# A change to a kernel

A Trainium2 kernel in Tile. Each change is traced through the code before it is run; then its result is given, and at the end why.

## The inputs

From the reference program:

~~~python
kernel_name = 'mk_adj_resnorm_d2_adj_1024_38a92d'
def setup_inputs(seed: int = 0):
    np.random.seed(seed)
    _w = jnp.asarray
    def _rec_inputs():
        import jax
        import jax.numpy as jnp
        _gk = jax.random.key(seed)
        x = -0.0003929 + 0.9999 * jax.random.normal(jax.random.fold_in(_gk, 1), (32, 512, 1024), jnp.float32)
        _w = (1.0 + jnp.arange(512, dtype=jnp.float32)) ** -0.5
        _w = _w / _w.mean()
        _pij = jnp.clip(0.0625 * _w[:, None] * _w[None, :], 0.0, 1.0)
        _a = jax.random.uniform(jax.random.fold_in(_gk, 2), (512, 512)) < _pij
        _a = jnp.logical_or(_a, jnp.swapaxes(_a, -1, -2))
        _a = jnp.logical_or(_a, jnp.eye(512, dtype=bool))
        _af = _a.astype(jnp.float32)
        _af = _af * jax.random.uniform(jax.random.fold_in(_gk, 3), (512, 512), jnp.float32, 0.05, 0.198159)
        adj = _af
        return x, adj
    x, adj = _rec_inputs()
    def _L0_gnn_setup():
        import jax, jax.numpy as jnp
        import numpy as np
        NEG_SLOPE = 0.01
        key = jax.random.key(seed)
        k1, k2, k3, k4, k5 = jax.random.split(key, 5)
        B, C, N, O = (32, 512, 1024, 512)
        x = jax.random.normal(k1, (B, C, N), dtype=jnp.float32)
        wq = jax.random.normal(k2, (C,), dtype=jnp.float32) * (1.0 / np.sqrt(C))
        wk = jax.random.normal(k3, (C,), dtype=jnp.float32) * (1.0 / np.sqrt(C))
        wm = jax.random.normal(k4, (O, C), dtype=jnp.float32) * (1.0 / np.sqrt(C))
        bm = jax.random.normal(k5, (O,), dtype=jnp.float32) * 0.01
        return {'x': x, 'wq': wq, 'wk': wk, 'wm': wm, 'bm': bm}
    _L0_gnn_all = _L0_gnn_setup()
    _L0_gnn_in = {k: v for k, v in _L0_gnn_all.items() if k in ('wq', 'wk', 'bm', )}
    del _L0_gnn_all
    def _L1_gnn_setup():
        import jax, jax.numpy as jnp
        import numpy as np
        DIM = 199
        K_HOP = 3
        def _khop_support(n, k):
            A = np.eye(n, dtype=np.float64)
            idx = np.arange(n)
            A[idx, (idx + 1) % n] = 1.0
            A[(idx + 1) % n, idx] = 1.0
            S = np.linalg.matrix_power(A, k)
            return (S > 0).astype(np.float32)
        key = jax.random.key(seed)
        kx, kk = jax.random.split(key)
        batch, n, f = (256, DIM, 1024)
        x = jax.random.normal(kx, (batch, n, f), dtype=jnp.float32)
        support = jnp.asarray(_khop_support(n, K_HOP))
        limit = float(np.sqrt(6.0 / (n + n)))
        kernel = jax.random.uniform(kk, (n, n), minval=-limit, maxval=limit, dtype=jnp.float32)
        bias = jnp.zeros((f,), dtype=jnp.float32)
        return {'x': x, 'support': support, 'kernel': kernel, 'bias': bias}
    _L1_gnn_all = _L1_gnn_setup()
    _L1_gnn_in = {k: v for k, v in _L1_gnn_all.items() if k in ('bias', )}
    del _L1_gnn_all
    return {
        "x": x,
        "adj": adj,
        "L0_gnn_wq": _L0_gnn_in["wq"],
        "L0_gnn_wk": _L0_gnn_in["wk"],
        "L0_gnn_bm": _L0_gnn_in["bm"],
        "L1_gnn_bias": _L1_gnn_in["bias"],
    }
~~~

## The kernel

This version passes the check below.

~~~python
from contextlib import ExitStack
import concourse.bass as bass
import concourse.tile as tile
from concourse import mybir
from concourse.masks import make_identity
from concourse._compat import with_exitstack
F32 = mybir.dt.float32
BF16 = mybir.dt.bfloat16
I8 = mybir.dt.int8
U32 = mybir.dt.uint32
AF = mybir.ActivationFunctionType
ALU = mybir.AluOpType
AX = mybir.AxisListType
NEG_SLOPE = 0.01
EPS = 1e-5
TINY = 2.0**-126
FAR = -1e30
@with_exitstack
def gat_gcn_resnorm_kernel(
    ctx: ExitStack,
    tc: tile.TileContext,
    x: bass.AP,
    adj: bass.AP,
    wq: bass.AP,
    wk: bass.AP,
    bm: bass.AP,
    bias: bass.AP,
    out: bass.AP,
):
    nc = tc.nc
    P = 128
    B, C, N = x.shape
    CT = C // P
    NT = N // P
    H = 512
    NH = N // H
    CE = C // 2 + 1
    ZW = C + 2
    G = P // 2
    RH = 60
    R = 2 * RH
    NB = N // R + 1
    LAST = N - (NB - 1) * R
    TL = 48
    NS = 2 * ((NB - 1) * RH + TL)
    const = ctx.enter_context(tc.tile_pool(name="const", bufs=1))
    xpool = ctx.enter_context(tc.tile_pool(name="xpool", bufs=12))
    tpool = ctx.enter_context(tc.tile_pool(name="tpool", bufs=2))
    gpool = ctx.enter_context(tc.tile_pool(name="gpool", bufs=1))
    ypool = ctx.enter_context(tc.tile_pool(name="ypool", bufs=4))
    vpool = ctx.enter_context(tc.tile_pool(name="vpool", bufs=4))
    junk = ctx.enter_context(tc.tile_pool(name="junk", bufs=1))
    small = ctx.enter_context(tc.tile_pool(name="small", bufs=3))
    ps_mm = ctx.enter_context(tc.tile_pool(name="ps_mm", bufs=3, space=bass.MemoryType.PSUM))
    ps_t = ctx.enter_context(tc.tile_pool(name="ps_t", bufs=1, space=bass.MemoryType.PSUM))
    dram = ctx.enter_context(tc.tile_pool(name="dram", bufs=1, space=bass.MemoryType.DRAM))
    ident = const.tile([P, P], F32, name="ident")
    make_identity(nc, ident)
    mhalf = const.tile([P, 1], F32, name="mhalf")
    nc.vector.memset(mhalf, -0.5)
    adj_sb = const.tile([P, CT, C], F32, name="adj_sb")
    nc.sync.dma_start(out=adj_sb, in_=adj.rearrange("(r p) c -> p r c", p=P))
    wq_sb = const.tile([P, CT], F32, name="wq_sb")
    nc.scalar.dma_start(out=wq_sb, in_=wq.rearrange("(t p) -> p t", p=P))
    wk_sb = const.tile([P, CT], F32, name="wk_sb")
    nc.scalar.dma_start(out=wk_sb, in_=wk.rearrange("(t p) -> p t", p=P))
    bm_sb = const.tile([P, CT], F32, name="bm_sb")
    nc.scalar.dma_start(out=bm_sb, in_=bm.rearrange("(t p) -> p t", p=P))
    bias_bc = const.tile([P, N], F32, name="bias_bc")
    nc.scalar.dma_start(out=bias_bc, in_=bias.partition_broadcast(P))
    tri = const.tile([P, 2, G], F32, name="tri")
    nc.vector.memset(tri, 1.0)
    for half in range(2):
        p0 = half * G
        nc.gpsimd.affine_select(
            out=tri[p0 : p0 + G, 0, :], in_=tri[p0 : p0 + G, 0, :], pattern=[[-2, G]],
            compare_op=ALU.is_ge, fill=0.0, base=half * RH, channel_multiplier=1,
        )
        nc.gpsimd.affine_select(
            out=tri[p0 : p0 + G, 1, :], in_=tri[p0 : p0 + G, 1, :], pattern=[[2, G]],
            compare_op=ALU.is_ge, fill=0.0, base=-2 - half * RH, channel_multiplier=-1,
        )
    nc.vector.memset(tri[:, :, 0:1], 1.0)
    for row, i in ((0, 0), (G, 1)):
        nc.vector.memset(tri[row : row + 1, i, :], 1.0)
        nc.vector.memset(tri[row : row + 1, 1 - i, :], 0.0)
    el = const.tile([P, 2], F32, name="el")
    nc.vector.memset(el[:, 0:1], 1.0)
    nc.vector.memset(el[:, 1:2], NEG_SLOPE)
    nc.vector.memset(el[0:1, :], 0.0)
    nc.vector.memset(el[G : G + 1, :], 0.0)
    nel = const.tile([P, 2], F32, name="nel")
    nc.vector.tensor_scalar(nel, el, -1.0, None, ALU.mult)
    first = const.tile([P, 2 * N - P], BF16, name="first")
    nc.vector.memset(first, TINY)
    nc.gpsimd.affine_select(
        out=first, in_=first, pattern=[[-1, 2 * N - P]], compare_op=ALU.is_ge,
        fill=0.0, base=N - P - 1, channel_multiplier=1,
    )
    zrow = const.tile([P, NT, ZW], F32, name="zrow")
    zs = const.tile([P, NB, ZW], F32, name="zs")
    nc.vector.memset(zs, 0.0)
    nc.vector.memset(zs[:, :, 0:1], FAR)
    nc.vector.memset(zs[:, :, C + 1 : ZW], 1.0)
    for row in (0, G):
        nc.vector.memset(zs[row : row + 1, :, C + 1 : ZW], 0.0)
    xs = {}
    def load(b, ct):
        xt = xpool.tile([P, N], F32, name=f"x_{b}_{ct}", tag="x")
        nc.sync.dma_start(out=xt, in_=x[b, ct * P : (ct + 1) * P, :])
        xs.setdefault(b, []).append(xt)
    for b in range(3):
        for ct in range(CT):
            load(b, ct)
    tdb = [dram.tile([3 * NS, ZW], F32, name=f"td{i}", tag=f"td{i}") for i in range(2)]
    for td in tdb:
        nc.sync.dma_start(
            out=td.rearrange("(s u) c -> s u c", u=3)[N:NS, 0, :], in_=zs[P + N - NS : P, 0, :]
        )
        odd = td.rearrange("(s w u) c -> s w (u c)", w=2, u=3)
        for r in range(0, NS // 2, P):
            n = min(P, NS // 2 - r)
            nc.sync.dma_start(
                out=odd[r : r + n, 1, ZW : 3 * ZW],
                in_=zs[0:n, 0:2, :].rearrange("p j c -> p (j c)"),
            )
    wmT = const.tile([P, CT, ZW], F32, name="wmT")
    for ct in range(CT):
        pt = ps_mm.tile([P, C], F32, name=f"pt_{ct}", tag="mm")
        for ot in range(CT):
            nc.tensor.transpose(
                pt[:, ot * P : (ot + 1) * P], adj_sb[:, ot, ct * P : (ct + 1) * P], ident
            )
        if ct % 2:
            nc.scalar.copy(wmT[:, ct, 1 : C + 1], pt)
        else:
            nc.vector.tensor_copy(wmT[:, ct, 1 : C + 1], pt)
    nc.vector.tensor_copy(wmT[:, :, 0], wq_sb)
    nc.vector.tensor_copy(wmT[:, :, C + 1], wk_sb)
    w1 = adj_sb
    nc.vector.tensor_tensor(w1, adj_sb, adj_sb, ALU.mult)
    for ct in range(CT):
        nc.vector.tensor_tensor(
            w1[:, ct, ct * P : (ct + 1) * P], w1[:, ct, ct * P : (ct + 1) * P], ident, ALU.add
        )
    info = {}
    ys = {}
    vs = {}
    ranks = {}
    due = {}
    gs = {}
    us = {}
    ops = {}
    zps = {}
    tabs = {}
    tds = {}
    mixes = {}
    bws = {}
    def project(b, nt, part):
        xb = xs[b]
        if part == 0:
            zps[b, nt] = ps_mm.tile([P, 2, H], F32, name=f"zp_{b}_{nt}", tag="mm")
        zp = zps[b, nt]
        for ct in range(part * CT // 2, (part + 1) * CT // 2):
            for h in range(2):
                nc.tensor.matmul(
                    zp[:, h, 0:CE],
                    xb[ct][:, nt * P : (nt + 1) * P],
                    wmT[:, ct, h * CE : (h + 1) * CE],
                    start=(ct == 0),
                    stop=(ct == CT - 1),
                )
        if part == 1:
            nc.scalar.copy(
                zrow[:, nt, :].rearrange("p (h c) -> p h c", h=2), zps.pop((b, nt))[:, :, 0:CE]
            )
    def spread(b):
        qb = ps_mm.tile([P, N], F32, name=f"qb_{b}", tag="mm")
        for nt in range(NT):
            nc.tensor.transpose(
                qb[:, nt * P : (nt + 1) * P], zrow[:, nt, 0:1].to_broadcast([P, P]), ident
            )
        qs = junk.tile([P, N], F32, name=f"qs_{b}", tag="qs")
        nc.scalar.copy(qs, qb)
        kc = small.tile([P, NT], F32, name=f"kc_{b}", tag="kc")
        nc.vector.tensor_copy(kc, zrow[:, :, C + 1])
        nc.vector.memset(zrow[:, :, C + 1], 1.0)
        td = tdb[b % 2]
        rank = small.tile([P, NT], F32, name=f"rank_{b}", tag="rank")
        ranki = small.tile([P, NT], U32, name=f"ranki_{b}", tag="ranki")
        sgn = small.tile([P, NT], F32, name=f"sgn_{b}", tag="sgn")
        qmax = small.tile([P, 1], F32, name=f"qmax_{b}", tag="qmax")
        bw = small.tile([P, 2], F32, name=f"bw_{b}", tag="bw")
        ranks[b] = (rank, ranki)
        tds[b] = td
        bws[b] = bw
        info[b] = (qs, kc, sgn, qmax)
    def place(b, nt):
        rank, ranki = ranks[b]
        qs = info[b][0]
        o = N - P - nt * P
        lt = junk.tile([P, N], I8, name=f"lt_{b}_{nt}", tag="lt")
        nc.vector.scalar_tensor_tensor(
            lt, qs, zrow[:, nt, 0:1], first[:, o : o + N],
            ALU.subtract, ALU.is_lt, accum_out=rank[:, nt : nt + 1],
        )
        nc.vector.tensor_scalar(ranki[:, nt : nt + 1], rank[:, nt : nt + 1], 3.0, None, ALU.mult)
    def send(b, nt):
        td, ranki = tds[b], ranks[b][1]
        sc = nc.gpsimd.indirect_dma_start(
            out=td[:, :],
            out_offset=bass.IndirectOffsetOnAxis(ap=ranki[:, nt : nt + 1], axis=0),
            in_=zrow[:, nt, :],
            in_offset=None,
            bounds_check=3 * N - 3,
            oob_is_err=False,
        )
        tc.declare_no_dep(sc.ins, group=f"sc_{b}", reason="ranks are distinct")
        tc.add_to_no_dep_group(f"sc_{b}", sc.ins)
    def order(b, nt):
        place(b, nt)
        send(b, nt)
    def top(b):
        qs, kc, sgn, qmax = info[b]
        nc.vector.tensor_reduce(qmax, qs, AX.X, ALU.max)
        nc.vector.tensor_scalar(bws[b], nel, qmax, None, ALU.mult)
    def count(b, nt):
        qs, kc, sgn, qmax = info[b]
        sg = junk.tile([P, N], I8, name=f"sg_{b}_{nt}", tag="sg")
        nc.scalar.activation(
            sg, qs, AF.Sign, bias=kc[:, nt : nt + 1], accum_out=sgn[:, nt : nt + 1]
        )
    def share(b):
        qs, kc, sgn, qmax = info[b]
        half = small.tile([P, NT], U32, name=f"half_{b}", tag="half")
        nc.vector.tensor_scalar(half, sgn, -0.25, 0.25 * N - 0.25, ALU.mult, ALU.add)
        idx = small.tile([P, NT], U32, name=f"idx_{b}", tag="idx")
        nc.vector.tensor_scalar(idx, half, 2.0, None, ALU.mult)
        t = small.tile([P, 2, NT], F32, name=f"tk_{b}", tag="tk")
        nc.vector.tensor_scalar(t[:, 0, :], kc, qmax, 0.0, ALU.add, ALU.min)
        nc.vector.tensor_scalar(t[:, 1, :], kc, qmax, 0.0, ALU.add, ALU.max)
        tl = small.tile([P, NT], F32, name=f"tl_{b}", tag="tl")
        nc.vector.scalar_tensor_tensor(tl, t[:, 0, :], NEG_SLOPE, t[:, 1, :], ALU.mult, ALU.add)
        ac = small.tile([P, NT, 3], F32, name=f"ac_{b}", tag="ac")
        nc.scalar.activation(ac[:, :, 1], t[:, 0, :], AF.Exp, scale=1.0 - NEG_SLOPE)
        nc.scalar.activation(ac[:, :, 2], t[:, 1, :], AF.Exp, scale=NEG_SLOPE - 1.0)
        info[b] = (idx, ac, kc, tl)
    def fetch(b):
        zd = tds[b].rearrange("(s u) c -> s u c", u=3)
        full = zd[0 : (NB - 1) * R, 0, :].rearrange("(j q p) c -> q p j c", q=2, p=RH)
        for half in range(2):
            r = (NB - 1) * R + half * RH
            n = min(RH, N - r)
            nc.sync.dma_start(
                out=zs[half * G + 1 : half * G + 1 + n, NB - 1, :], in_=zd[r : r + n, 0, :]
            )
        for j0, j1 in ((0, 2), (NB - 2, NB - 1), (2, NB - 2)):
            for half in range(2):
                nc.sync.dma_start(
                    out=zs[half * G + 1 : half * G + 1 + RH, j0:j1, :],
                    in_=full[half, :, j0:j1, :],
                )
    def weigh(b, part):
        bw = bws[b]
        if part == 0:
            w = small.tile([P, 2, NB], F32, name=f"w_{b}", tag="w")
            lt = junk.tile([P, 2, NB, G], F32, name=f"lw_{b}", tag="lw")
            tabs[b] = (lt, w)
        lt, w = tabs[b]
        some = ((NB - 2, NB), (0, 2)) if part == 0 else ((0, NB - 2), (2, NB))
        for i, (j0, j1) in enumerate(some):
            nc.scalar.activation(
                w[:, i, j0:j1], zs[:, j0:j1, 0], AF.Exp,
                bias=bw[:, i : i + 1], scale=el[:, i : i + 1],
            )
        for i, (j0, j1) in enumerate(some):
            nc.vector.tensor_tensor(
                lt[:, i, j0:j1],
                tri[:, i, :].unsqueeze(1).to_broadcast([P, j1 - j0, G]),
                w[:, i, j0:j1].unsqueeze(2).to_broadcast([P, j1 - j0, G]),
                ALU.mult,
            )
    def table(b, step):
        lt, td = tabs[b][0], tds[b].rearrange("(s w u) c -> s w u c", w=2, u=3)
        tp = ps_t.tile([P, 2, H], F32, name=f"tp_{b}_{step}", tag="t")
        js = (NB - 1 - step, step)
        for h in range(2):
            for i, j in enumerate(js):
                nc.tensor.matmul(
                    tp[i * G : (i + 1) * G, h, 0:CE], lt[:, i, j, :],
                    zs[:, j, h * CE : (h + 1) * CE], start=True, stop=True,
                )
        ts = tpool.tile([P, ZW], F32, name=f"ts_{b}_{step}", tag="ts")
        nc.scalar.copy(ts.rearrange("p (h c) -> p h c", h=2), tp[:, :, 0:CE])
        for i, j in enumerate(js):
            to = j - 1 + 2 * i
            if 0 <= to < NB and i == 0:
                nc.gpsimd.tensor_copy(zs[0:1, to, 1:ZW], ts[0:1, 1:ZW])
            elif 0 <= to < NB:
                nc.scalar.copy(zs[G : G + 1, to, 1:ZW], ts[G : G + 1, 1:ZW])
        for i, j in enumerate(js):
            n = RH if j < NB - 1 else TL
            nc.sync.dma_start(
                out=td[j * RH : j * RH + n, 0, 1 + i, :], in_=ts[i * G + 1 : i * G + 1 + n, :]
            )
    def pick(b, mt):
        idx = info[b][0]
        if mt == 0:
            gs[b] = gpool.tile([P, NT, 3 * ZW], F32, name=f"g_{b}", tag="g")
        nc.gpsimd.indirect_dma_start(
            out=gs[b][:, mt, :],
            out_offset=None,
            in_=tds[b].rearrange("(s u) c -> s (u c)", u=3),
            in_offset=bass.IndirectOffsetOnAxis(ap=idx[:, mt : mt + 1], axis=0),
            bounds_check=N,
            oob_is_err=False,
        )
    def shares(b, k0=0, k1=NT):
        idx, ac, kc, tl = info[b]
        if k0 == 0:
            g = gs.pop(b).rearrange("p k (u c) -> p k u c", u=3)
            ra = small.tile([P, NT, 3], F32, name=f"ra_{b}", tag="ra")
            mixes[b] = (g, ra)
        g, ra = mixes[b]
        n, ks = k1 - k0, slice(k0, k1)
        t = small.tile([P, NT], F32, name=f"s_{b}_{k0}", tag="s")[:, 0:n]
        den = small.tile([P, NT], F32, name=f"den_{b}_{k0}", tag="den")[:, 0:n]
        nc.vector.tensor_tensor(t, g[:, ks, 0, 0], kc[:, ks], ALU.add)
        nc.vector.scalar_tensor_tensor(t, t, NEG_SLOPE, t, ALU.mult, ALU.max)
        nc.vector.tensor_tensor(t, t, tl[:, ks], ALU.subtract)
        nc.scalar.activation(ac[:, ks, 0], t, AF.Exp)
        nc.vector.tensor_tensor(ra[:, ks], g[:, ks, :, C + 1], ac[:, ks], ALU.mult)
        nc.vector.tensor_reduce(den, ra[:, ks], AX.X, ALU.add)
        nc.vector.reciprocal(den, den)
        nc.vector.tensor_tensor(
            ra[:, ks], ac[:, ks], den.unsqueeze(2).to_broadcast([P, n, 3]), ALU.mult
        )
    def scale(b, some):
        g, ra = mixes[b]
        for k in some:
            u = g[:, k, 1, 1 : C + 1]
            nc.scalar.activation(u, u, AF.Copy, scale=ra[:, k, 1:2])
    def gain(b, some):
        g, ra = mixes[b]
        for k in some:
            u = g[:, k, 1, 1 : C + 1]
            for i in (2, 0):
                nc.vector.scalar_tensor_tensor(
                    u, g[:, k, i, 1 : C + 1], ra[:, k, i : i + 1], u, ALU.mult, ALU.add
                )
            us.setdefault(b, []).append(u)
    def stats(key, t):
        who = "_".join(str(i) for i in key)
        st = small.tile([P, NH, 6], F32, name=f"st_{who}", tag="st")
        for h in range(NH):
            nc.vector.bn_stats(st[:, h, :], t[:, h * H : (h + 1) * H])
        mv = small.tile([P, 2], F32, name=f"mv_{who}", tag="mv")
        nc.vector.bn_aggr(mv, st)
        due[key] = [t, mv]
    def root(*key):
        mv = due[key][1]
        rs = small.tile([P, 1], F32, name="rs_" + "_".join(str(i) for i in key), tag="rs")
        nc.gpsimd.tensor_scalar(rs, mv[:, 1:2], EPS, None, ALU.add)
        nc.gpsimd.tensor_tensor(rs, rs, mhalf, ALU.pow)
        due[key].append(rs)
    def shift(*key):
        t, mv, rs = due[key]
        nb = small.tile([P, 1], F32, name="nb_" + "_".join(str(i) for i in key), tag="nb")
        nc.vector.scalar_tensor_tensor(nb, mv[:, 0:1], -1.0, rs, ALU.mult, ALU.mult)
        due[key].append(nb)
    def apply(*key):
        t, mv, rs, nb = due.pop(key)
        nc.scalar.activation(t, t, AF.Identity, bias=nb, scale=rs)
    def turn(b, ot):
        ub = us[b]
        op = ps_mm.tile([P, N], F32, name=f"op_{b}_{ot}", tag="mm")
        for mt in range(NT):
            nc.tensor.transpose(
                op[:, mt * P : (mt + 1) * P], ub[mt][:, ot * P : (ot + 1) * P], ident
            )
        t = ypool.tile([P, N], F32, name=f"y_{b}_{ot}", tag="y")
        nc.scalar.activation(t, op, AF.Relu, bias=bm_sb[:, ot : ot + 1])
        ys.setdefault(b, []).append(t)
    def join(b, ot):
        if ot > 0:
            shift(0, b, ot - 1)
        t = ys[b][ot]
        nc.vector.tensor_tensor(t, t, xs[b][ot], ALU.add)
        stats((0, b, ot), t)
        if ot > 0:
            apply(0, b, ot - 1)
    def layer1(b, mt, h, cts=range(CT)):
        yt = ys[b]
        if (b, mt) not in ops:
            ops[b, mt] = ps_mm.tile([P, N], F32, name=f"o1_{b}_{mt}", tag="mm")
        for ct in cts:
            nc.tensor.matmul(
                ops[b, mt][:, h * H : (h + 1) * H],
                w1[:, ct, mt * P : (mt + 1) * P],
                yt[ct][:, h * H : (h + 1) * H],
                start=(ct == 0),
                stop=(ct == CT - 1),
            )
    def layer1g(b, mts, ct):
        for mt in mts:
            for h in range(NH):
                layer1(b, mt, h, (ct,))
    def stats1(b, mt):
        t = vpool.tile([P, N], F32, name=f"v_{b}_{mt}", tag="v")
        nc.vector.tensor_tensor(t, ops.pop((b, mt)), bias_bc, ALU.add)
        stats((1, b, mt), t)
        vs[b, mt] = t
    def store(b, mt):
        nc.sync.dma_start(out=out[b, mt * P : (mt + 1) * P, :], in_=vs.pop((b, mt)))
    def last(b, mt):
        op = ops.pop((b, mt))
        t = vpool.tile([P, N], F32, name=f"v_{b}_{mt}", tag="v")
        st = small.tile([P, NH, 6], F32, name=f"st_1_{b}_{mt}", tag="st")
        mv = small.tile([P, 2], F32, name=f"mv_1_{b}_{mt}", tag="mv")
        halves = [slice(h * H, (h + 1) * H) for h in range(NH)]
        for h, some in enumerate(halves):
            nc.vector.tensor_tensor(t[:, some], op[:, some], bias_bc[:, some], ALU.add)
            nc.vector.bn_stats(st[:, h, :], t[:, some])
            if h == 0:
                shift(1, b, mt - 1)
                apply(1, b, mt - 1)
                store(b, mt - 1)
        nc.vector.bn_aggr(mv, st)
        due[1, b, mt] = [t, mv]
        root(1, b, mt)
        shift(1, b, mt)
        t, mv, rs, nb = due.pop((1, b, mt))
        nc.scalar.activation(t[:, halves[0]], t[:, halves[0]], AF.Identity, bias=nb, scale=rs)
        nc.vector.tensor_scalar(
            t[:, halves[1]], t[:, halves[1]], rs, nb, ALU.mult, ALU.add
        )
        for some in halves:
            nc.sync.dma_start(out=out[b, mt * P : (mt + 1) * P, some], in_=t[:, some])
    def begin():
        for z in range(NT):
            project(0, z, 0)
            project(0, z, 1)
        spread(0)
        for nt in range(NT):
            order(0, nt)
        top(0)
        fetch(0)
        for z in range(NT):
            project(1, z, 0)
            project(1, z, 1)
            count(0, z)
        share(0)
        weigh(0, 0)
        weigh(0, 1)
        spread(1)
        for z in range(NT):
            project(2, z, 0)
            if 2 * z < NB:
                table(0, 2 * z)
            if z < NT // 2:
                order(1, 2 * z)
            project(2, z, 1)
            if 2 * z + 1 < NB:
                table(0, 2 * z + 1)
            if z < NT // 2:
                order(1, 2 * z + 1)
            if z == NT // 2:
                for mt in range(NT):
                    pick(0, mt)
                top(1)
                fetch(1)
            if z >= NT // 2:
                for nt in range(3 * z - 12, min(3 * z - 9, NT)):
                    count(1, nt)
        spread(2)
        share(1)
    def opening():
        place(2, 0)
        weigh(1, 0)
        place(2, 1)
        place(2, 2)
        table(1, 0)
        table(1, 1)
        weigh(1, 1)
        shares(0, 0, NT // 2)
        for k in range(NT // 2):
            scale(0, [k])
            gain(0, [k])
            if k % 2:
                table(1, 2 + k // 2)
        shares(0, NT // 2, NT)
        for k in range(NT // 2, NT):
            scale(0, [k])
            gain(0, [k])
            if k % 2:
                table(1, 2 + k // 2)
        for nt in range(3):
            send(2, nt)
        for ot in range(CT):
            turn(0, ot)
            if ot < NB - 6:
                table(1, 6 + ot)
            join(0, ot)
            root(0, 0, ot)
            load(3, ot)
        shift(0, 0, CT - 1)
        apply(0, 0, CT - 1)
        for mt in range(NT):
            pick(1, mt)
        for nt in range(3, NT):
            place(2, nt)
            send(2, nt)
        for nt in range(NT):
            count(2, nt)
        top(2)
        fetch(2)
        for ct in range(CT):
            layer1g(0, range(CT - 1), ct)
        for mt in range(CT - 1):
            stats1(0, mt)
            root(1, 0, mt)
        for ct in range(CT):
            layer1g(0, (CT - 1,), ct)
        shares(1, 0, NT // 2)
        scale(1, range(NT // 2))
        gain(1, range(NT // 2))
    def slot(s):
        new, mid, old = s + 2, s + 1, s - 1
        tz, oz = NT // 2, NT // 2 - 1
        for z in range(NT):
            step, ot = 2 * (z - tz), z - oz
            project(new, z, 0)
            if z == 0:
                for mt in range(CT - 1):
                    shift(1, old, mt)
                stats1(old, CT - 1)
            if step >= 0:
                table(mid, step)
            if ot == 0:
                turn(s, ot)
            if 0 < ot <= CT:
                root(0, s, ot - 1)
            project(new, z, 1)
            if z == 0:
                root(1, old, CT - 1)
                shares(s, NT // 2, NT)
                apply(1, old, 0)
            if z == 1:
                scale(s, (4, 5))
                gain(s, (4, 5))
                shift(1, old, CT - 1)
                apply(1, old, 1)
            if z == 2:
                weigh(mid, 0)
                weigh(mid, 1)
                scale(s, (6, 7))
                gain(s, (6, 7))
                apply(1, old, 2)
            if 0 < ot < CT:
                turn(s, ot)
            if step >= 0:
                table(mid, step + 1)
            if 0 <= ot < CT:
                join(s, ot)
            if z == 3:
                share(mid)
                apply(1, old, CT - 1)
            if ot == CT:
                shift(0, s, CT - 1)
                apply(0, s, CT - 1)
            if z < CT:
                store(old, z)
            if new + 1 < B and 0 < ot <= CT:
                load(new + 1, ot - 1)
        spread(new)
        layer1(s, 0, 0, range(0, CT // 2))
        table(mid, NB - 1)
        layer1(s, 0, 0, range(CT // 2, CT))
        for h in range(CT * NH):
            if h > 0:
                layer1(s, h // NH, h % NH)
            if h < 3:
                for nt in range(3 * h, min(3 * h + 3, NT)):
                    place(new, nt)
                    count(new, nt)
                    if h == 0:
                        send(new, nt)
            if h == 2:
                for mt in range(NT):
                    pick(mid, mt)
                for nt in range(3, NT):
                    send(new, nt)
                stats1(s, 0)
                root(1, s, 0)
                top(new)
                fetch(new)
            if h == 4:
                stats1(s, 1)
                root(1, s, 1)
            if h == 6:
                stats1(s, 2)
                root(1, s, 2)
                shares(mid, 0, NT // 2)
                scale(mid, range(NT // 2))
                gain(mid, range(NT // 2))
    def end():
        s, mid, old = B - 2, B - 1, B - 3
        for mt in range(CT - 1):
            shift(1, old, mt)
        stats1(old, CT - 1)
        root(1, old, CT - 1)
        shares(s, NT // 2, NT)
        for k in range(NT // 2, NT):
            scale(s, [k])
            gain(s, [k])
            if k % 2:
                apply(1, old, k // 2 - 2)
        weigh(mid, 0)
        shift(1, old, CT - 1)
        weigh(mid, 1)
        share(mid)
        for ot in range(CT):
            turn(s, ot)
            if ot > 0:
                table(mid, ot - 1)
            join(s, ot)
            root(0, s, ot)
            if ot < 2:
                apply(1, old, 2 + ot)
        for mt in range(CT):
            store(old, mt)
        shift(0, s, CT - 1)
        apply(0, s, CT - 1)
        step = CT - 1
        for ct in range(CT):
            for mt in range(CT - 1):
                layer1g(s, (mt,), ct)
                if mt < 2 and step < NB:
                    table(mid, step)
                    step += 1
        for mt in range(NT):
            pick(mid, mt)
        for mt in range(CT - 1):
            stats1(s, mt)
            root(1, s, mt)
        for ct in range(CT):
            layer1g(s, (CT - 1,), ct)
        for mt in range(CT - 1):
            shift(1, s, mt)
        stats1(s, CT - 1)
        root(1, s, CT - 1)
        for k0 in range(0, NT, 2):
            shares(mid, k0, k0 + 2)
            scale(mid, range(k0, k0 + 2))
            gain(mid, range(k0, k0 + 2))
            if k0 < 6:
                apply(1, s, k0 // 2)
        for ot in range(CT):
            turn(mid, ot)
            join(mid, ot)
            root(0, mid, ot)
        shift(0, mid, CT - 1)
        apply(0, mid, CT - 1)
        shift(1, s, CT - 1)
        apply(1, s, CT - 1)
        for mt in range(CT):
            store(s, mt)
        for ct in range(CT):
            layer1g(mid, range(CT - 1), ct)
        for ct in range(CT):
            layer1g(mid, (CT - 1,), ct)
        for mt in range(CT - 1):
            stats1(mid, mt)
            root(1, mid, mt)
            if mt > 0:
                shift(1, mid, mt - 1)
                apply(1, mid, mt - 1)
                store(mid, mt - 1)
        last(mid, CT - 1)
    with tc.manual_schedule():
        begin()
        opening()
        for s in range(1, B - 2):
            slot(s)
        end()
_INS = ["x", "adj", "L0_gnn_wq", "L0_gnn_wk", "L0_gnn_bm", "L1_gnn_bias"]
_OUTS = [((32, 512, 1024), "float32")]
def kernel(**inputs):
    import numpy as _np
    import concourse.bacc as _bacc
    import concourse.tile as _tile
    from concourse import mybir as _mybir
    from concourse.bass_utils import run_bass_kernel_spmd as _run
    nc = _bacc.Bacc("TRN2", target_bir_lowering=False, num_devices=1)
    arrays, args = {}, []
    for name in _INS:
        a = _np.ascontiguousarray(inputs[name])
        arrays[f"in_{name}_dram"] = a
        args.append(nc.dram_tensor(f"in_{name}_dram", a.shape, _mybir.dt.from_np(a.dtype), kind="ExternalInput").ap())
    for i, (shape, dtype) in enumerate(_OUTS):
        dt = _mybir.dt.from_np(_np.dtype(dtype))
        args.append(nc.dram_tensor(f"out_{i}_dram", shape, dt, kind="ExternalOutput").ap())
    with _tile.TileContext(nc) as tc:
        gat_gcn_resnorm_kernel(tc, *args)
    r = _run(nc, [arrays], core_ids=[0])
    got = tuple(r.results[0][f"out_{i}_dram"] for i in range(len(_OUTS)))
    return got[0]
~~~

## The check

Each version is built for the chip and then run in the instruction-level simulator with its race detector on. The run must end, and the outputs must be finite and agree with the reference within bounds. A version can fail by a data race, a semaphore race, a deadlock, NaN or inf, wrong values, a read of memory that it has not written, or a refusal by the build. The simulator fills memory that was never written with NaN and refuses most reads of bytes that still belong to an earlier tile. Tile gives a tile its slot at its first write; tiles of one tag take their slots in the order in which the code first writes them, while other ready work may be reordered; a deadlock over slots is found when the kernel is built.

## Change 1, to the kernel above

~~~diff
--- before.py
+++ after.py
@@ -174,14 +174,14 @@
             nc.scalar.copy(
                 zrow[:, nt, :].rearrange("p (h c) -> p h c", h=2), zps.pop((b, nt))[:, :, 0:CE]
             )
-    def spread(b):
+    def spread(b, copy=nc.scalar.copy):
         qb = ps_mm.tile([P, N], F32, name=f"qb_{b}", tag="mm")
         for nt in range(NT):
             nc.tensor.transpose(
                 qb[:, nt * P : (nt + 1) * P], zrow[:, nt, 0:1].to_broadcast([P, P]), ident
             )
         qs = junk.tile([P, N], F32, name=f"qs_{b}", tag="qs")
-        nc.scalar.copy(qs, qb)
+        copy(qs, qb)
         kc = small.tile([P, NT], F32, name=f"kc_{b}", tag="kc")
         nc.vector.tensor_copy(kc, zrow[:, :, C + 1])
         nc.vector.memset(zrow[:, :, C + 1], 1.0)
@@ -315,7 +315,7 @@
             bounds_check=N,
             oob_is_err=False,
         )
-    def shares(b, k0=0, k1=NT):
+    def own(b, k0=0, k1=NT):
         idx, ac, kc, tl = info[b]
         if k0 == 0:
             g = gs.pop(b).rearrange("p k (u c) -> p k u c", u=3)
@@ -324,17 +324,24 @@
         g, ra = mixes[b]
         n, ks = k1 - k0, slice(k0, k1)
         t = small.tile([P, NT], F32, name=f"s_{b}_{k0}", tag="s")[:, 0:n]
-        den = small.tile([P, NT], F32, name=f"den_{b}_{k0}", tag="den")[:, 0:n]
         nc.vector.tensor_tensor(t, g[:, ks, 0, 0], kc[:, ks], ALU.add)
         nc.vector.scalar_tensor_tensor(t, t, NEG_SLOPE, t, ALU.mult, ALU.max)
         nc.vector.tensor_tensor(t, t, tl[:, ks], ALU.subtract)
         nc.scalar.activation(ac[:, ks, 0], t, AF.Exp)
+    def norm(b, k0=0, k1=NT):
+        idx, ac, kc, tl = info[b]
+        g, ra = mixes[b]
+        n, ks = k1 - k0, slice(k0, k1)
+        den = small.tile([P, NT], F32, name=f"den_{b}_{k0}", tag="den")[:, 0:n]
         nc.vector.tensor_tensor(ra[:, ks], g[:, ks, :, C + 1], ac[:, ks], ALU.mult)
         nc.vector.tensor_reduce(den, ra[:, ks], AX.X, ALU.add)
         nc.vector.reciprocal(den, den)
         nc.vector.tensor_tensor(
             ra[:, ks], ac[:, ks], den.unsqueeze(2).to_broadcast([P, n, 3]), ALU.mult
         )
+    def shares(b, k0=0, k1=NT):
+        own(b, k0, k1)
+        norm(b, k0, k1)
     def scale(b, some):
         g, ra = mixes[b]
         for k in some:
@@ -368,9 +375,12 @@
         nb = small.tile([P, 1], F32, name="nb_" + "_".join(str(i) for i in key), tag="nb")
         nc.vector.scalar_tensor_tensor(nb, mv[:, 0:1], -1.0, rs, ALU.mult, ALU.mult)
         due[key].append(nb)
-    def apply(*key):
+    def apply(*key, by=None):
         t, mv, rs, nb = due.pop(key)
-        nc.scalar.activation(t, t, AF.Identity, bias=nb, scale=rs)
+        if by is None:
+            nc.scalar.activation(t, t, AF.Identity, bias=nb, scale=rs)
+        else:
+            by.tensor_scalar(t, t, rs, nb, ALU.mult, ALU.add)
     def turn(b, ot):
         ub = us[b]
         op = ps_mm.tile([P, N], F32, name=f"op_{b}_{ot}", tag="mm")
@@ -446,43 +456,50 @@
         top(0)
         fetch(0)
         for z in range(NT):
+            if z == NT - 2:
+                weigh(0, 0)
+            if z == NT - 1:
+                weigh(0, 1)
             project(1, z, 0)
+            if z == NT - 1:
+                table(0, 0)
             project(1, z, 1)
             count(0, z)
+        table(0, 1)
         share(0)
-        weigh(0, 0)
-        weigh(0, 1)
         spread(1)
         for z in range(NT):
+            step = 2 * z + 2
+            for nt in range(2 * z, 2 * z + 2):
+                if nt < NT:
+                    place(1, nt)
             project(2, z, 0)
-            if 2 * z < NB:
-                table(0, 2 * z)
+            if step < NB:
+                table(0, step)
             if z < NT // 2:
-                order(1, 2 * z)
+                send(1, 2 * z)
             project(2, z, 1)
-            if 2 * z + 1 < NB:
-                table(0, 2 * z + 1)
+            if step + 1 < NB:
+                table(0, step + 1)
             if z < NT // 2:
-                order(1, 2 * z + 1)
-            if z == NT // 2:
+                send(1, 2 * z + 1)
+            if z == NT // 2 - 1:
+                top(1)
+                fetch(1)
                 for mt in range(NT):
                     pick(0, mt)
-                top(1)
-                fetch(1)
-            if z >= NT // 2:
-                for nt in range(3 * z - 12, min(3 * z - 9, NT)):
+            if z >= NT // 2 - 1:
+                for nt in range(2 * z - 6, min(2 * z - 4, NT)):
                     count(1, nt)
+            if z == NT - 2:
+                weigh(1, 0)
+        weigh(1, 1)
+        table(1, 0)
+        share(1)
         spread(2)
-        share(1)
     def opening():
-        place(2, 0)
-        weigh(1, 0)
-        place(2, 1)
-        place(2, 2)
-        table(1, 0)
+        shares(0, 0, NT // 2)
         table(1, 1)
-        weigh(1, 1)
-        shares(0, 0, NT // 2)
         for k in range(NT // 2):
             scale(0, [k])
             gain(0, [k])
@@ -494,8 +511,6 @@
             gain(0, [k])
             if k % 2:
                 table(1, 2 + k // 2)
-        for nt in range(3):
-            send(2, nt)
         for ot in range(CT):
             turn(0, ot)
             if ot < NB - 6:
@@ -507,10 +522,8 @@
         apply(0, 0, CT - 1)
         for mt in range(NT):
             pick(1, mt)
-        for nt in range(3, NT):
-            place(2, nt)
-            send(2, nt)
         for nt in range(NT):
+            order(2, nt)
             count(2, nt)
         top(2)
         fetch(2)
@@ -536,8 +549,6 @@
                 stats1(old, CT - 1)
             if step >= 0:
                 table(mid, step)
-            if ot == 0:
-                turn(s, ot)
             if 0 < ot <= CT:
                 root(0, s, ot - 1)
             project(new, z, 1)
@@ -551,17 +562,18 @@
                 shift(1, old, CT - 1)
                 apply(1, old, 1)
             if z == 2:
-                weigh(mid, 0)
-                weigh(mid, 1)
                 scale(s, (6, 7))
                 gain(s, (6, 7))
+                weigh(mid, 0)
                 apply(1, old, 2)
-            if 0 < ot < CT:
+            if 0 <= ot < CT:
                 turn(s, ot)
             if step >= 0:
                 table(mid, step + 1)
             if 0 <= ot < CT:
                 join(s, ot)
+            if step == 0:
+                weigh(mid, 1)
             if z == 3:
                 share(mid)
                 apply(1, old, CT - 1)
@@ -572,7 +584,7 @@
                 store(old, z)
             if new + 1 < B and 0 < ot <= CT:
                 load(new + 1, ot - 1)
-        spread(new)
+        spread(new, nc.vector.tensor_copy)
         layer1(s, 0, 0, range(0, CT // 2))
         table(mid, NB - 1)
         layer1(s, 0, 0, range(CT // 2, CT))
@@ -607,35 +619,35 @@
         s, mid, old = B - 2, B - 1, B - 3
         for mt in range(CT - 1):
             shift(1, old, mt)
+        shares(s, NT // 2, NT)
+        scale(s, range(NT // 2, NT))
+        gain(s, range(NT // 2, NT))
+        for mt in range(CT - 1):
+            apply(1, old, mt)
+        weigh(mid, 0)
         stats1(old, CT - 1)
         root(1, old, CT - 1)
-        shares(s, NT // 2, NT)
-        for k in range(NT // 2, NT):
-            scale(s, [k])
-            gain(s, [k])
-            if k % 2:
-                apply(1, old, k // 2 - 2)
-        weigh(mid, 0)
-        shift(1, old, CT - 1)
-        weigh(mid, 1)
-        share(mid)
         for ot in range(CT):
             turn(s, ot)
-            if ot > 0:
-                table(mid, ot - 1)
+            if ot > 1:
+                table(mid, ot - 2)
+            if ot == 2:
+                weigh(mid, 1)
             join(s, ot)
             root(0, s, ot)
-            if ot < 2:
-                apply(1, old, 2 + ot)
+            if ot == 0:
+                shift(1, old, CT - 1)
+                apply(1, old, CT - 1, by=nc.vector)
+        share(mid)
+        shift(0, s, CT - 1)
+        apply(0, s, CT - 1)
         for mt in range(CT):
             store(old, mt)
-        shift(0, s, CT - 1)
-        apply(0, s, CT - 1)
-        step = CT - 1
+        step = 2
         for ct in range(CT):
             for mt in range(CT - 1):
                 layer1g(s, (mt,), ct)
-                if mt < 2 and step < NB:
+                if step < NB:
                     table(mid, step)
                     step += 1
         for mt in range(NT):
@@ -647,14 +659,19 @@
             layer1g(s, (CT - 1,), ct)
         for mt in range(CT - 1):
             shift(1, s, mt)
-        stats1(s, CT - 1)
-        root(1, s, CT - 1)
-        for k0 in range(0, NT, 2):
-            shares(mid, k0, k0 + 2)
+            apply(1, s, mt)
+        own(mid, 0, 2)
+        norm(mid, 0, 2)
+        scale(mid, range(0, 2))
+        for k0 in range(2, NT, 2):
+            own(mid, k0, k0 + 2)
+            if k0 == 2:
+                stats1(s, CT - 1)
+                root(1, s, CT - 1)
+            gain(mid, range(k0 - 2, k0))
+            norm(mid, k0, k0 + 2)
             scale(mid, range(k0, k0 + 2))
-            gain(mid, range(k0, k0 + 2))
-            if k0 < 6:
-                apply(1, s, k0 // 2)
+        gain(mid, range(NT - 2, NT))
         for ot in range(CT):
             turn(mid, ot)
             join(mid, ot)
@@ -667,8 +684,8 @@
             store(s, mt)
         for ct in range(CT):
             layer1g(mid, range(CT - 1), ct)
-        for ct in range(CT):
-            layer1g(mid, (CT - 1,), ct)
+        for h in range(NH):
+            layer1(mid, CT - 1, h)
         for mt in range(CT - 1):
             stats1(mid, mt)
             root(1, mid, mt)
~~~

### Trace

1. Hunks in order, with NT=8, CT=4, NB=9, RH=60, G=64.
- `spread` gains a `copy` argument (PSUM `qb` to SBUF `qs`).
- `shares` splits into `own` and `norm` (tags `s`, `den`, `ra`, `ac`).
- `apply` gains `by`.
- `begin`: `weigh(0,*)`, tables, `place`/`send`, `pick`, `fetch(1)`, `count(1,*)`, `weigh(1,*)`, `table(1,0)` and `share(1)` move (`zs`, `zrow`, `lw`, `td`, `qs`).
- `opening`: batch 1's head leaves; batch 2's `place`/`send` become `order`.
- `slot`: `turn(s,0)` later, `weigh(mid,1)` after `table(mid,1)`, `spread` by VectorE.
- `end`: `stats1(old,3)`, applies, `weigh`, `share` and tables move, the final gains are pipelined, and the last `layer1` runs half by half.

2. New `copy(qs, qb)` on VectorE: `qb` is [128,1024] fp32 in PSUM and `qs` is fp32 SBUF, one PSUM input. The Trainium skill's PSUM page allows VectorE to read PSUM. `place` compares `qs` with `zrow` exactly, so the copy must keep bits; fp32 to fp32 does. The default `nc.scalar.copy` is evaluated after `nc = tc.nc`. Old readers of `qs` (`place`, `count`, `top`) all stand in the preceding slot, so the single `qs` slot can free.

3. `own`/`norm`: is `ra` written before it is read? `own` only creates it at `k0 == 0`. `norm` writes `ra[:, ks]` by the product, then reduces, then writes the final shares. `ac[:, ks, 0]` comes from the Exp in `own`, parts 1 and 2 from `share`. Calling them back to back gives the old instruction sequence.

4. `by.tensor_scalar(t, t, rs, nb, ALU.mult, ALU.add)`: fp32 [128,1] scalars, SBUF data, the same formula as Identity with scale and bias. `nb` was just written on VectorE; the skill's VectorE page warns that such a [P,1] read is stale without a semaphore. Both are tile accesses under Tile, which records this read-after-write and emits the wait. Nothing is inside a critical section.

5. `begin`, first loop. z=6: `weigh(0,0)` makes `w` and `lt`, reading `zs[:, 7:9, 0]` and `zs[:, 0:2, 0]`. `fetch(0)` and `top(0)` precede it in code. z=7: `weigh(0,1)` fills i=0 j 0..6 and i=1 j 2..8. Then `project(1,7,0)`, `table(0,0)` with js=(8,0), `project(1,7,1)`. `zp_1_7` stays open in an `mm` slot while `tp` uses the separate `ps_t` banks, so its open accumulation groups share no bank with `tp`. `table(0,1)` follows the loop with js=(7,1).
Can ScalarE block itself? `weigh(0,0)` waits for `fetch(0)`, which waits for the sends of batch 0; those need `place(0,*)`, `zrow` and the first fills of `td0`, all issued earlier. No cycle.

6. Second loop, step=2z+2. z=0: tables 2,3; z=1: 4,5; z=2: 6,7; z=3: 8, and 9 fails `step + 1 < NB`. With 0 and 1 all nine run once, in carry order.
Is `zrow` of batch 1 overwritten before it is sent? z=0 places 0,1, sends 0, then `project(2,0,1)` writes `zrow[:,0]`, then sends 1. z=1 places 2,3, sends 2, then column 1 is rewritten, already sent. z=3 sends 6, rewrites 3, sends 7. z=4 and later only rewrite columns sent by z=3. The order closes the question.

7. At z=3: `top(1)`, `fetch(1)`, then `pick(0,*)`. `fetch(1)` reads `td1` after all eight sends of batch 1 and overwrites `zs` after `table(0,8)` read it. `pick(0)` reads `td0`, a different DRAM tile, after the table stores. `count(1,nt)`: `range(2z-6, min(2z-4, 8))` gives 0,1 / 2,3 / 4,5 / 6,7 at z=3..6 and is empty at z=7. All eight `sgn` columns exist before `share(1)`.
`weigh(1,0)` at z=6 takes the one `lw` slot, free since `table(0,8)`. `weigh(1,1)`, `table(1,0)`, `share(1)` follow, then `spread(2)`: batch 1's `qs` readers are over, `project(2,7,1)` is done.

8. `opening`: table 1, then 2,3 (k=1,3), 4,5 (k=5,7), then 6,7,8 for ot 0..2. Complete. `order(2,nt)` comes after `pick(1)`; `zrow` still holds batch 2, since `project(3,..)` begins in `slot(1)`. Sends go to `td0`, whose last reader is `pick(0)`, in `begin`; the no-dep group `sc_2` only covers the sends among themselves. `fetch(2)` comes after `table(1,8)`.

9. `slot`: part 0 of `weigh` must cover the two tables before part 1. Table 0 uses i=0 j=8 and i=1 j=0; table 1 uses j=7 and j=1. Part 0 fills (7,9) and (0,2), exactly those. z=4 runs tables 0 and 1, then `weigh(mid,1)`; z=5 begins table 2, needing j=6 and j=2 from part 1. Carries write `zs[..., 1:ZW]`, and `weigh` reads column 0, so the late exponentials see no altered input. `turn(s,0)` at z=3 follows gain(6,7) at z=2.

10. `end`, s=30, mid=31, old=29. Shares, gains, applies 0..2, `weigh(31,0)`, then `stats1(29,3)`. Does the held `o1_29_3` starve `turn`? It holds one of three `mm` slots and is freed by a VectorE instruction earlier than the first join. `root(1,29,3)` wants an `rs` slot while the three earlier ones have their applies already issued. `root(0,30,0)` also fits, and `apply(1,29,3, by=nc.vector)` then ends the last old one. From ot=1 each `join` retires the prior `rs`, `mv`, `nb`.
Tables: ot=2 gives 0 then part 1, ot=3 gives 1, then step 2..8 within twelve trips. `share(31)` precedes `pick(31,*)`, which needs `idx`. `g` has one slot; `turn(30,3)` is its last reader, before the picks.

11. Final pipeline: own/norm/scale 0,1; then k0=2: own 2,3, stats of (30,3), gain 0,1, norm, scale; likewise 4 and 6; last gain 6,7. `us[31]` is appended in order 0..7. Each gain follows its own scale and norm.
Does late `apply(1,s,3)` jam `rs`? During `root(0,31,ot)` the live ones are (1,30,3), the current one and at most one whose apply is already issued: three of three. Slots come from a free pool, so `root(0,31,2)` may take the slot of (0,31,0), and no cycle forms. The last `layer1(mid, 3, h)` runs ct 0..3 per half, each half its own bank with start at ct 0. Its PSUM slot waits on `stats1(31,0)`, which needs only earlier matmuls.

12. Space: no new tag and no larger tile. Weighing all: no fault found. The riskiest new access is `table(mid,0)` and `table(mid,1)` running before `weigh(mid,1)`, closed by `some = ((NB - 2, NB), (0, 2)) if part == 0`; next is the early rewrite of `zrow`, closed by `send(1, 2 * z)` ahead of `project(2, z, 1)`. The forecast is a pass, with the residual risk in slot waits across engines.

Verdict before the run: it passes the check (chance of passing: 91 in 100).

### Result

The version passed the check. It also gave the right result on a Trainium2 chip.

## Why change 1 passed

A near version deadlocked:

~~~text
DeadlockException: Deadlock detected!
Tile rs_0_30_0_17354 (needed by I-17355, InstTensorScalarPtr from kernel.py::370) is waiting for a slot of tag 'rs' of pool 'small' (bufs=3); all of that tag's slots are held by rs_1_29_0_17225, rs_1_29_1_17254, rs_1_29_2_17273.
If the tiles on a line above must be live at the same time, raise bufs= for their tag or give some of them another tag.
  line 719, in kernel: with _tile.TileContext(nc) as tc:
~~~

From that version to this one:

~~~diff
--- before.py
+++ after.py
@@ -618,10 +618,14 @@
     def end():
         s, mid, old = B - 2, B - 1, B - 3
+        for mt in range(CT - 1):
+            shift(1, old, mt)
         shares(s, NT // 2, NT)
         scale(s, range(NT // 2, NT))
         gain(s, range(NT // 2, NT))
+        for mt in range(CT - 1):
+            apply(1, old, mt)
         weigh(mid, 0)
-        for mt in range(CT - 1):
-            shift(1, old, mt)
+        stats1(old, CT - 1)
+        root(1, old, CT - 1)
         for ot in range(CT):
             turn(s, ot)
@@ -632,13 +636,10 @@
             join(s, ot)
             root(0, s, ot)
+            if ot == 0:
+                shift(1, old, CT - 1)
+                apply(1, old, CT - 1, by=nc.vector)
         share(mid)
         shift(0, s, CT - 1)
         apply(0, s, CT - 1)
-        stats1(old, CT - 1)
-        root(1, old, CT - 1)
-        for mt in range(CT - 1):
-            apply(1, old, mt, by=nc.vector)
-        shift(1, old, CT - 1)
-        apply(1, old, CT - 1, by=nc.vector)
         for mt in range(CT):
             store(old, mt)
~~~

The easiest place to break is tag `rs` of pool `small`, three slots, on entering `end()`. The last `slot` has already run `root(1, s, 0)`, `root(1, s, 1)` and `root(1, s, 2)` for batch 29, so all three slots are held until each `apply` reads its `rs`.

This version writes `shift(1, old, mt)` for three mt at the top and `apply(1, old, mt)` for three mt before `stats1(old, CT - 1)` and `root(1, old, CT - 1)`. The fourth old tile and then `root(0, s, 0)` therefore meet slots whose last readers stand earlier. At `ot == 0`, `apply(1, old, CT - 1, by=nc.vector)` ends the fourth. From ot=1 each `join` issues `apply(0, b, ot - 1)` before the next `root`.

The near version put those three applies after the turn loop. The message shows it: `rs_0_30_0_17354` waits while `rs_1_29_0_17225`, `rs_1_29_1_17254` and `rs_1_29_2_17273` hold every slot. Their last readers, the three applies on VectorE, came later in code than the waiting `root(0, s, 0)`. Before them in VectorE's order stood `shift(0, s, 0)` of the join at ot=1, which reads the very `rs` that `root(0, s, 0)` could not write. That closed the cycle, and nothing freed a slot. The rule, bufs=3 against live tiles of one tag, comes from the code and the message. The near version got no program; this one passed in the simulator and on a chip.

The trace in hindsight. The forecast was right. Step 10 decided it: it said that `root(1,29,3)` wants a slot "while the three earlier ones have their applies already issued", which is exactly what the near version lacked. Step 11 repeated the count for batch 31.

One false statement, in step 2: old readers of `qs` "all stand in the preceding slot". For `slot(1)`, the `qs` of batch 2 is read in `opening`, by `order(2, nt)`, `count(2, nt)` and `top(2)`; they still come before `spread(3)`.

Step 12 ranked the `weigh` halves and `zrow` as riskiest and left `rs` inside "slot waits across engines". The result settles that doubt for this order. No step rested on a left-out line.

To carry over. When a tail is reordered so that an `apply` moves relative to the next `root`, count the live tiles of each small tag at every new first write, including those left by the preceding stage, and check that a slot's last reader stands earlier in the code or, if later, does not itself wait behind something that needs the new tile. In `slot`, `root(1, old, CT - 1)` stands before `apply(1, old, 0)` and passes, because that apply runs on ScalarE and does not need the fourth `rs`.
